# A change to a kernel

A Trainium2 kernel in Tile for eight cores. Each change is traced through the code before it is run; then its result is given, and at the end why.

## The inputs

From the reference program:

~~~python
kernel_name = 'mk_seq_preln_d1_jaxref_r8_11cc29'
~~~

The reference program's inputs, by name, type and shape, before any split over the cores:

~~~text
L0_attn_x: bfloat16 [4, 256, 512]
L0_attn_in_proj_w: bfloat16 [18560, 512]
L0_attn_conv_w: bfloat16 [10240, 1, 4]
L0_attn_conv_b: bfloat16 [10240]
L0_attn_dt_bias: bfloat16 [128]
L0_attn_A_log: bfloat16 [128]
L0_attn_D: bfloat16 [128]
L0_attn_norm_w: bfloat16 [8192]
L0_attn_out_proj_w: bfloat16 [512, 8192]
L0_ffn_w1: bfloat16 [1792, 512]
L0_ffn_w1_scale: bfloat16 [14, 4]
L0_ffn_w3: bfloat16 [1792, 512]
L0_ffn_w3_scale: bfloat16 [14, 4]
L0_ffn_w2: bfloat16 [512, 1792]
L0_ffn_w2_scale: bfloat16 [4, 14]
~~~

## The kernel

This version passes the check below. Lines that stand in the diff are not repeated here, as marked.

~~~python
import numpy as np
import ml_dtypes
import concourse.bass as bass
import concourse.tile as tile
from concourse import mybir
BF = mybir.dt.bfloat16
F32 = mybir.dt.float32
ACT = mybir.ActivationFunctionType
ALU = mybir.AluOpType
ENG = mybir.EngineType
GROUPS = [list(range(8))]
def input_shard_spec():
    ab = ("core_a", "core_b")
    abh = ("core_a", "core_b", "hbm")
    return {
        "L0_attn_dt_bias": (abh,),
        "L0_attn_A_log": (abh,),
        "L0_attn_D": (abh,),
        "L0_attn_norm_w": (abh,),
        "L0_attn_out_proj_w": (None, abh),
        "L0_ffn_w1": ("hbm", ab),
        "L0_ffn_w1_scale": ("hbm", ab),
        "L0_ffn_w3": ("hbm", ab),
        "L0_ffn_w3_scale": ("hbm", ab),
        "L0_ffn_w2": (ab, "hbm"),
        "L0_ffn_w2_scale": (ab, "hbm"),
    }
def kernel(tc, ins, outs):
    from contextlib import ExitStack
    nc = tc.nc
    V, S, PE, G, SY = nc.vector, nc.scalar, nc.tensor, nc.gpsimd, nc.sync
    x = ins["L0_attn_x"].rearrange("b (z p) d -> p (b z) d", p=128)
    w_in = ins["L0_attn_in_proj_w"]
    out = outs[0]
    es = ExitStack()
    with es:
        cst = es.enter_context(tc.tile_pool(name="cst", bufs=1))
        wk = es.enter_context(tc.tile_pool(name="wk", bufs=2))
        ps = es.enter_context(tc.tile_pool(name="ps", bufs=1, space=bass.MemoryType.PSUM))
        es.enter_context(tc.manual_schedule(engines={ENG.Activation, ENG.PE, ENG.DVE}))
        cnt = {}
        def mm(shape, dt, name):
            return ps.tile(shape, dt, name=name, tag="mm", bufs=3)
        pid = nc.partition_id()
        idn = np.zeros((128, 192), dtype=np.float32)
        idn[:, 0:128] = np.eye(128)
        idn[0:64, 128:192] = np.eye(64)
# ... lines 48 to 54 stand in the diff
                rm[64 + 16 * j + h, h, :] = -1
        cm[80:112, 384] = -1
        cm[96:112, 385] = -1
        jj = np.arange(64)[:, None]
        rm[0:64, :, :] = ((np.arange(256)[None, :] % 64) < jj)[:, None, :]
        rm[0] = 1
        lsa = NEG * ((np.arange(128)[None, :] % 64) == jj)
        lsa[0] = NEG * (np.arange(128) >= 64)
        lsb = NEG * ((np.arange(128)[None, :] - 64) == jj)
        lsb[0] = 0
        cm[0:64, 0:128] = lsa
        cm[0:64, 128:256] = lsb
        cm[:, 386:514] = np.triu(np.ones((128, 128)))
        cm[0, 514:578] = 1
# ... lines 69 to 78 stand in the diff
        SY.dma_start(out=xa[:, 0:2, :], in_=x[:, 0:2, :])
# ... lines 80 to 140 stand in the diff
        zer = cst.tile([128, 256], BF, name="zer")
        V.memset(zer[:], 1.0)
        ones = cst.tile([128, 1], BF, name="ones")
        G.memset(ones[:], 1.0)
        hps = [cst.tile([128, 2, 260], BF, name=f"hp{i}") for i in range(4)]
        for t in hps:
            G.memset(t[:, :, 0:4], 0.0)
        wdtT = cst.tile([128, 4, 128], BF, name="wdtT")
        V.memset(wdtT[:], 0.0)
        def rsqrt_eps(dst, src, mul):
            n, p = dst.shape[1], dst.shape[0]
            tmp = wk.tile([128, 8], F32, name="rs_tmp", bufs=3)
            V.tensor_scalar(out=tmp[0:p, 0:n], in0=src, scalar1=mul, scalar2=1e-5, op0=ALU.mult, op1=ALU.add)
            G.tensor_tensor(out=dst, in0=tmp[0:p, 0:n], in1=nhalf[0:p, 0:1].to_broadcast([p, n]), op=ALU.pow)
        xnT, lnst = {}, {}
        def ln_stat(b):
            mv = wk.tile([128, 2, 2], F32, name="mv")
            for z in range(2):
                st = wk.tile([128, 6], F32, name="bn_st")
                V.bn_stats(out=st[:], in_=xa[:, 2 * b + z, :])
                V.bn_aggr(out=mv[:, z, :], in_=st[:])
            rs = wk.tile([128, 2], F32, name="ln_rs")
            rsqrt_eps(rs[:], mv[:, :, 1], 1.0)
            lnst[b] = (mv, rs)
        def ln_x(b):
            mv, rs = lnst[b]
            xT = wk.tile([128, 4, 256], BF, name="xT", bufs=4)
            pt = mm([128, 4, 256], BF, "ptx")
            for z in range(2):
                xn = wk.tile([128, 512], BF, name="xn")
                V.tensor_scalar(out=xn[:], in0=xa[:, 2 * b + z, :], scalar1=mv[:, z, 0:1], scalar2=rs[:, z : z + 1], op0=ALU.subtract, op1=ALU.mult)
                for k in range(4):
                    PE.transpose(pt[:, k, 128 * z : 128 * z + 128], xn[:, 128 * k : 128 * k + 128], ident)
            if b % 2:
                S.copy(out=xT[:], in_=pt[:])
            else:
                V.tensor_copy(out=xT[:], in_=pt[:])
            xnT[b] = xT
        WT = cst.tile([128, 4, 2304], BF, name="WT")
        def wtrans(e2, eng):
            pt = mm([128, 4, 256], BF, "ptw")
            for k in range(4):
                for e in range(2):
                    if e2 < 5:
                        o_ = pt[:, k, :].rearrange("p (e a q) -> p a e q", e=2, a=2)[:, e]
                    else:
                        o_ = pt[:, k, 128 * e : 128 * e + 128]
                    PE.transpose(o_, wn[:, 2 * e2 + e, 128 * k : 128 * k + 128], ident)
            if eng is S:
# ... lines 190 to 217 stand in the diff
        tri = cmt[:, 386:514]
        LSt = [cst.tile([128, 4, 3, 128], BF, name=f"LSt{h}") for h in range(2)]
        for h in range(2):
            G.memset(LSt[h][64:128], 1.0)
            G.tensor_copy(out=LSt[h][0:64], in_=cmt[0:64, 0:384].rearrange("p (v s) -> p v s", v=3).unsqueeze(1).to_broadcast([64, 4, 3, 128]))
        dtts = {}
        up = lambda t: t[:].bitcast(BF).rearrange("p (t two) -> p t two", two=2)[:, :, 1]
        def dt_mm(half):
            pd = mm([128, 512], F32, "pd")
            for b in range(2):
                for k in range(4):
                    PE.matmul(pd[:, 256 * b : 256 * b + 256], lhsT=wdtT[:, k, :], rhs=xnT[2 * half + b][:, k, :], start=(b == 0 and k == 0), stop=(k == 3), skip_group_check=True)
            dt_ = wk.tile([128, 512], F32, name="dt_", bufs=1)
            S.activation(dt_[:], pd[:], ACT.Softplus, bias=par[:, 18:19])
            return dt_
        dtbs = {}
        def dt_a(half, dt_):
            V.tensor_scalar(out=dt_[:], in0=dt_[:], scalar1=0.0, scalar2=100.0, op0=ALU.max, op1=ALU.min)
            dtb = wk.tile([128, 512], BF, name="dtb", bufs=1)
            V.tensor_copy(out=dtb[:], in_=dt_[:])
            V.tensor_scalar(out=dt_[:], in0=dt_[:], scalar1=Acol[:, 0:1], scalar2=None, op0=ALU.mult)
            Ac = wk.tile([128, 512], F32, name="Ac", bufs=1)
            for b in range(2):
                V.tensor_tensor_scan(out=Ac[:, 256 * b : 256 * b + 256], data0=zer[:], data1=dt_[:, 256 * b : 256 * b + 256],
                                     initial=0.0, op0=ALU.mult, op1=ALU.add)
            V.scalar_tensor_tensor(out=dt_[:], in0=up(Ac), scalar=msk[:, 0:1], in1=Ac[:], op0=ALU.mult, op1=ALU.add)
            V.scalar_tensor_tensor(out=Ac[:], in0=up(dt_), scalar=msk[:, 1:2], in1=dt_[:], op0=ALU.mult, op1=ALU.add)
            dtbs[half] = (dtb, Ac)
        def dt_b(half):
            dtb, Ac = dtbs[half]
            LS = LSt[half]
            u = up(Ac)[64:112, :].rearrange("p (t s) -> p t s", t=4)
            for v in range(3):
                V.tensor_copy(out=LS[64:112, :, v, :], in_=u)
            pdt = mm([128, 4, 128], BF, "pdt")
            for tb in range(4):
                PE.transpose(pdt[:, tb, :], dtb[:, 128 * tb : 128 * tb + 128], ident)
            dtt = wk.tile([128, 4, 16], BF, name="dtt")
            V.tensor_copy(out=dtt[:], in_=pdt[:, :, 64:80])
            dtts[half] = dtt
        def r_dma(b):
            R, LS, bb = Rt[b % 2], LSt[b // 2], b % 2
            for j in range(3):
                SY.dma_start(out=R[112 + j : 113 + j, :, :], in_=LS[64 + 16 * j : 80 + 16 * j, 2 * bb : 2 * bb + 2, 0, :])
        hsTs, sgs, xchs = {}, {}, {}
        hpb = {}
        def proj(b, c0):
            pp = mm([128, 2, 256], F32, "pp")
            for i in range(2):
                c = c0 + i
                for k in range(4):
                    PE.matmul(pp[:, i, :], lhsT=WT[:, k, 128 * c : 128 * c + 128], rhs=xnT[b][:, k, :], start=(k == 0 and i == 0), stop=(k == 3), skip_group_check=True)
            return pp
        def a_proj(b, j):
            pp = proj(b, 2 * j)
            hp = hps[cnt.setdefault("hp", 0) % 4]
            cnt["hp"] += 1
            hpb[j] = hp
            if j % 2 == 0:
                V.tensor_copy(out=hp[:, :, 4:260], in_=pp[:])
            else:
                S.copy(out=hp[:, :, 4:260], in_=pp[:])
        def a_conv(b, js):
            hsT = hsTs[b]
            pcs = [ps.tile([128, 2, 256], F32, name=f"pc{a}", tag=f"pc{a}", bufs=1) for a in range(2)]
            for i, j in enumerate(js):
                for k in range(4):
                    for e in range(2):
                        for a in range(2):
                            PE.matmul(pcs[a][64 * e : 64 * e + 64, i, :], lhsT=dgw[64 * a : 64 * a + 64, 2 * j + e, k, :],
                                      rhs=hpb[j][64 * a : 64 * a + 64, e, 1 + k : 257 + k], start=(k == 0 and i == 0), stop=(k == 3), skip_group_check=True)
            for i, j in enumerate(js):
                for a in range(2):
                    c = 2 * j + a
                    S.activation(hsT[:, c, :], pcs[a][:, i, :], ACT.Silu, bias=par[:, 8 + c : 9 + c])
        def g_tile(b, j):
            pp = proj(b, 10 + 2 * j)
            S.activation(sgs[b][:, 2 * j : 2 * j + 2, :], pp[:], ACT.Silu)
        def xch_half(b, z):
            if z == 0:
                xchs[b] = wk.tile([128, 2, 16, 64], BF, name="xch", bufs=2)
            xch = xchs[b]
            pt = mm([128, 16, 64], BF, "ptx2")
            ptf = pt[:].rearrange("p h d -> p (h d)")
            for c in range(8):
                PE.transpose(ptf[:, 128 * c : 128 * c + 128], hsTs[b][:, 2 + c, 128 * z : 128 * z + 128], ident)
            V.tensor_tensor(out=xch[:, z], in0=pt[:], in1=dtts[b // 2][:, 2 * (b % 2) + z, :].unsqueeze(2).to_broadcast([128, 16, 64]), op=ALU.mult)
        def a_thunks(b):
            hsTs[b] = wk.tile([128, 10, 256], BF, name="hsT")
            sgs[b] = wk.tile([128, 8, 256], BF, name="sg")
            d = {f"P{j}": (lambda j=j: a_proj(b, j)) for j in range(5)}
            d.update(C01=lambda: a_conv(b, (0, 1)), C23=lambda: a_conv(b, (2, 3)), C4=lambda: a_conv(b, (4,)))
            d.update({f"G{j}": (lambda j=j: g_tile(b, j)) for j in range(4)})
            d.update({f"X{z}": (lambda z=z: xch_half(b, z)) for z in range(2)})
            return d
        def go(d, names):
            for n_ in names.split():
# ... lines 315 to 327 stand in the diff
        go(a0, "P2")
        go(a0, "C01")
        wtrans(4, S)
        mk_dgw(4)
        mk_dgw(5)
        go(a0, "P3")
        wtrans(5, V)
        mk_dgw(6)
        mk_dgw(7)
        go(a0, "P4 C23")
# ... lines 338 to 364 stand in the diff
        fl = lambda t: t[:].rearrange("p j f -> p (j f)")
        def prep_wo(c):
            pt = mm([128, 512], BF, "pto")
            for o in range(4):
                PE.transpose(pt[:, 128 * o : 128 * o + 128], won[:, o, 128 * c : 128 * c + 128], ident)
# ... lines 370 to 393 stand in the diff
            bb = b % 2
            hsT = hsTs[b]
            pcb = mm([128, 384], F32, "pcb")
            PE.matmul(pcb[:, 0:256], lhsT=hsT[:, 0, 0:128], rhs=hsT[:, 1, :], start=True, stop=True, skip_group_check=True)
            PE.matmul(pcb[:, 256:384], lhsT=hsT[:, 0, 128:256], rhs=hsT[:, 1, 128:256], start=False, stop=True, skip_group_check=True)
            cb0 = wk.tile([128, 256], BF, name="cb0")
            cb1 = wk.tile([128, 128], BF, name="cb1")
            V.tensor_tensor(out=cb0[:, 0:128], in0=pcb[:, 0:128], in1=tri, op=ALU.mult)
            V.tensor_copy(out=cb0[:, 128:256], in_=pcb[:, 128:256])
            V.tensor_tensor(out=cb1[:], in0=pcb[:, 256:384], in1=tri, op=ALU.mult)
            M0 = [wk.tile([128, 8, 256], BF, name="M0", bufs=2) for _ in range(2)]
            M1 = [wk.tile([128, 8, 128], BF, name="M1", bufs=2) for _ in range(2)]
            M0s[b], M1s[b] = M0, M1
            pend = None
            yield
            for q in range(2):
                hs8 = slice(8 * q, 8 * q + 8)
                for s in range(3):
                    E0 = wk.tile([128, 1024], BF, name="E0", bufs=3)
                    if s < 2:
                        Ev = E0[:].rearrange("p (h v l) -> p h v l", h=8, v=2)
                        for v in range(2):
                            l0 = 128 * s + 64 * v
                            pe_ = ps.tile([128, 8, 64], F32, name="pe_", tag="pe", bufs=2)
                            PE.matmul(pe_[:], lhsT=LS[0:115, 2 * bb + s, v, :], rhs=R[0:115, hs8, l0 : l0 + 64], start=True, stop=True)
                            S.activation(Ev[:, :, v, :], pe_[:], ACT.Exp)
                    else:
                        Ev = E0[:].rearrange("p (h l) -> p h l", h=8)
                        for i in range(2):
                            pe_ = ps.tile([128, 4, 128], F32, name="pe_", tag="pe", bufs=2)
                            PE.matmul(pe_[:], lhsT=LS[0:115, 2 * bb, 2, :], rhs=R[0:115, 8 * q + 4 * i : 8 * q + 4 * i + 4, 128:256], start=True, stop=True)
                            S.activation(Ev[:, 4 * i : 4 * i + 4, :], pe_[:], ACT.Exp)
                    if s == 0:
                        o_, c_ = M0[q][:, :, 0:128], cb0[:, 0:128]
                    elif s == 1:
                        o_, c_ = M1[q][:], cb1[:]
                    else:
                        o_, c_ = M0[q][:, :, 128:256], cb0[:, 128:256]
                    if pend:
                        pend()
                    pend = lambda o_=o_, c_=c_, E0=E0: V.tensor_tensor(out=o_, in0=E0[:].rearrange("p (h l) -> p h l", h=8), in1=c_.unsqueeze(1).to_broadcast([128, 8, 128]), op=ALU.mult)
                    if q == 1 and s == 2:
                        pend()
                    yield
        yrs = {}
        def y_thunks(b):
            hsT, sg, xch = hsTs[b], sgs[b], xchs[b]
            M0, M1 = M0s[b], M1s[b]
            g = sg
            pss = ps.tile([128, 2], F32, name="pss", tag="pss", bufs=1)
            def ss_mm(cp, g2):
                for i in range(2):
                    c = 2 * cp + i
                    for tb in range(2):
                        PE.matmul(pss[:, tb : tb + 1], lhsT=g2[:, i, 128 * tb : 128 * tb + 128], rhs=ones[:], start=(c == 0 and tb == 0), stop=(c == 7), skip_group_check=True)
            g2s = {}
            def y_(cp):
                py = ps.tile([128, 2, 256], F32, name="py", tag=f"pc{cp % 2}", bufs=1)
                for i in range(2):
                    c = 2 * cp + i
                    for hh in range(2):
                        PE.matmul(py[64 * hh : 64 * hh + 64, i, :], lhsT=dgD[:, c, 64 * hh : 64 * hh + 64], rhs=hsT[:, 2 + c, :], start=(i == 0), stop=False, skip_group_check=True)
                for i in range(2):
                    c = 2 * cp + i
                    for hh in range(2):
                        h = 2 * c + hh
                        PE.matmul(py[64 * hh : 64 * hh + 64, i, :], lhsT=xch[:, 0, h, :], rhs=M0[h // 8][:, h % 8, :], start=False, stop=False, skip_group_check=True)
                    for hh in range(2):
                        h = 2 * c + hh
                        PE.matmul(py[64 * hh : 64 * hh + 64, i, 128:256], lhsT=xch[:, 1, h, :], rhs=M1[h // 8][:, h % 8, :], start=False, stop=(i == 1), skip_group_check=True)
# ... lines 464 to 470 stand in the diff
                g2s[cp] = g2
            ysend = wk.tile([128, 2, 512], BF, name="ysend")
            rstd = wk.tile([128, 2], F32, name="rstd")
            def s_(cp):
                ss_mm(cp, g2s[cp])
                if cp == 3:
                    rsqrt_eps(rstd[:], pss[:], 1.0 / 1024.0)
            def o_(tb):
                po = mm([128, 512], F32, "po")
                for c in range(8):
                    PE.matmul(po[:], lhsT=g[:, c, 128 * tb : 128 * tb + 128], rhs=WoT[:, c, :], start=(c == 0), stop=(c == 7))
                V.tensor_scalar(out=ysend[:, tb, :], in0=po[:], scalar1=rstd[:, tb : tb + 1], scalar2=None, op0=ALU.mult)
            def send():
                yrt = cst.tile([128, 2, 512], BF, name=f"yr{b}")
                yr = yrt[:]
                with tc.collective(replica_groups=GROUPS, shared_outs=[yr], sems=1) as cc:
                    (recv,) = cc.sems
                    inc = cc.remote_dma_broadcast_einops(
                        yr.rearrange("q z f -> q (z f)").rearrange_multi_partition("(R p) f -> R p f", R=8),
                        ysend[:].rearrange("q z f -> q (z f)").rearrange_multi_partition("(S p) f -> S p f", S=8),
                        remote_sem=recv, rearrange="R S p f -> S R p f")
                    cc.wait_inc(recv, inc, acquire=[yr])
                yrs[b] = yr
            d = {f"Y{i}": (lambda i=i: y_(i)) for i in range(4)}
            d.update({f"S{i}": (lambda i=i: s_(i)) for i in range(4)})
            d.update({f"O{i}": (lambda i=i: o_(i)) for i in range(2)})
# ... lines 497 to 511 stand in the diff
            mv = wk.tile([128, 2], F32, name="mv2")
# ... lines 513 to 519 stand in the diff
            V.tensor_scalar(out=xn[0:T], in0=x2[0:T], scalar1=mv[0:T, 0:1], scalar2=rs[0:T, 0:1], op0=ALU.subtract, op1=ALU.mult)
            yield
# ... lines 522 to 569 stand in the diff
                for d in ds:
                    if n_ in d:
                        d[n_]()
                        break
                else:
                    raise KeyError(n_)
        def e_thunks(b):
            it = e_gen(b)
            d = {f"E{i}": (lambda: next(it, None)) for i in range(6)}
            d["CB"] = lambda: next(it)
# ... lines 580 to 622 stand in the diff
~~~

## The check

Each version is built for the chip and then run in the instruction-level simulator with its race detector on. The run must end, and the outputs must be finite and agree with the reference within bounds. A version can fail by a data race, a semaphore race, a deadlock, NaN or inf, wrong values, a read of memory that it has not written, or a refusal by the build. The simulator fills memory that was never written with NaN and refuses most reads of bytes that still belong to an earlier tile. Tile gives a tile its slot at its first write; tiles of one tag take their slots in the order in which the code first writes them, while other ready work may be reordered; a deadlock over slots is found when the kernel is built.

## Change 1, to the kernel above

~~~diff
--- before.py
+++ after.py
@@ -48,7 +48,7 @@
         idn[64:128, 128:192] = np.eye(64)
         ident_d = nc.inline_tensor(idn.astype(ml_dtypes.bfloat16), name="ident_c")
         NEG = -1.0e30
-        cm = np.zeros((128, 1282), dtype=np.float32)
+        cm = np.zeros((128, 962), dtype=np.float32)
         rm = np.zeros((112, 16, 256), dtype=np.float32)
         for j in range(3):
             for h in range(16):
@@ -69,10 +69,10 @@
         cm[1, 578:642] = 1
         for r in range(8):
             for p in range(16):
-                for t in range(6):
-                    cm[16 * r + p, 642 + 96 * t + 16 * t + p] = 1
+                for t in range(4):
+                    cm[16 * r + p, 642 + 64 * t + 16 * t + p] = 1
                 for t in range(2):
-                    cm[16 * r + p, 1218 + 32 * t + 16 * t + p] = 1
+                    cm[16 * r + p, 898 + 32 * t + 16 * t + p] = 1
         cm_d = nc.inline_tensor(cm.astype(ml_dtypes.bfloat16), name="cm_c")
         rm_d = nc.inline_tensor(rm.astype(ml_dtypes.bfloat16).reshape(112, 4096), name="rm_c")
         xa = cst.tile([128, 8, 512], BF, name="xa")
@@ -80,61 +80,60 @@
         idt = cst.tile([128, 192], BF, name="idt")
         G.dma_start(out=idt[:], in_=ident_d[:, :])
         ident, ident2 = idt[:, 0:128], idt[:, 128:192]
+        wn = cst.tile([128, 18, 512], BF, name="wn")
+        S.dma_start(out=wn[:, 0:2, :], in_=w_in[16384:18432].rearrange("(n g p) d -> g p n d", n=2, g=8)[bass.ds(pid, 1)].rearrange("g p n d -> (g p) n d"))
         wn_dt = cst.tile([16, 512], BF, name="wn_dt")
         S.dma_start(out=wn_dt[:], in_=w_in[bass.ds(pid * 16 + 18432, 16), :])
-        cwr = cst.tile([10, 2, 64, 4], BF, name="cwr")
-        cwd = ins["L0_attn_conv_w"]
-        cw_bc = cwd[8192:10240].rearrange("(a g e q) o k -> g e a q (o k)", a=2, g=8, e=2)
-        cw_hs = cwd[0:8192].rearrange("(g j a e q) o k -> g j e a q (o k)", g=8, j=4, a=2, e=2)
         SY.dma_start(out=xa[:, 2:4, :], in_=x[:, 2:4, :])
-        wn = cst.tile([128, 18, 512], BF, name="wn")
-        S.dma_start(out=wn[:, 0:2, :], in_=w_in[16384:18432].rearrange("(n g p) d -> g p n d", n=2, g=8)[bass.ds(pid, 1)].rearrange("g p n d -> (g p) n d"))
+        cwr = cst.tile([64, 128, 4], BF, name="cwr")
+        cwd = ins["L0_attn_conv_w"].rearrange("(n p) o k -> n p (o k)", p=128)
+        cwh = ins["L0_attn_conv_w"].rearrange("(j a p) o k -> j a p (o k)", a=2, p=128)
         for a in range(2):
-            S.dma_start(out=cwr[0:2, a], in_=cw_bc[bass.ds(pid, 1), :, a].rearrange("g e q k -> (g e) q k"))
-        cw_hs2 = cwd[0:8192].rearrange("(g j a e q) o k -> (g j) a e q (o k)", g=8, j=4, a=2, e=2)
-        for e in range(2):
-            for a in range(2):
-                (S, SY)[e].dma_start(out=cwr[2 + e : 10 : 2, a], in_=cw_hs2[bass.ds(pid * 4, 4), a, e])
+            S.dma_start(out=cwr[32 * a : 32 * a + 1], in_=cwd[bass.ds(pid + (64 + 8 * a), 1), :, :])
+            S.dma_start(out=cwr[32 * a + 1 : 32 * a + 5], in_=cwh[bass.ds(pid * 4, 4), a])
         rows = cst.tile([20, 128], BF, name="rows")
         V.memset(rows[:], 0.0)
         cb = ins["L0_attn_conv_b"]
-        S.dma_start(out=rows[8:10, :], in_=cb[8192:10240].rearrange("(a g q) -> g a q", a=2, g=8)[bass.ds(pid, 1)].rearrange("g a q -> (g a) q"))
-        S.dma_start(out=rows[10:18, :], in_=cb.rearrange("(n p) -> n p", p=128)[bass.ds(pid * 8, 8), :])
+        G.dma_start(out=rows[8:10, :], in_=cb[8192:10240].rearrange("(a g q) -> g a q", a=2, g=8)[bass.ds(pid, 1)].rearrange("g a q -> (g a) q"))
+        G.dma_start(out=rows[10:18, :], in_=cb.rearrange("(n p) -> n p", p=128)[bass.ds(pid * 8, 8), :])
         for i, nm in enumerate(("dt_bias", "A_log")):
             G.dma_start(out=rows[18 + i : 19 + i, 64:112].rearrange("o (j h) -> o j h", j=3), in_=ins[f"L0_attn_{nm}"].rearrange("(o h) -> o h", o=1).unsqueeze(1).to_broadcast([1, 3, 16]))
         G.dma_start(out=rows[0:8, :], in_=ins["L0_attn_norm_w"].rearrange("(n p) -> n p", p=128))
-        def ld_w(eng, t0, n, base):
-            eng.dma_start(out=wn[:, t0 : t0 + n, :], in_=w_in[bass.ds(pid * 1024 + base, 128 * n), :].rearrange("(n p) d -> p n d", p=128))
-        ld_w(SY, 2, 2, 8192)
-        ld_w(SY, 4, 2, 8192 + 256)
-        ld_w(S, 6, 2, 8192 + 512)
-        ld_w(SY, 8, 2, 8192 + 768)
-        ld_w(S, 10, 4, 0)
-        ld_w(SY, 14, 4, 512)
+        def ld_w(t0, n, base):
+            SY.dma_start(out=wn[:, t0 : t0 + n, :], in_=w_in[bass.ds(pid * 1024 + base, 128 * n), :].rearrange("(n p) d -> p n d", p=128))
+        ld_w(2, 2, 8192)
+        ld_w(4, 2, 8192 + 256)
+        ld_w(6, 2, 8192 + 512)
+        ld_w(8, 2, 8192 + 768)
+        ld_w(10, 4, 0)
+        ld_w(14, 4, 512)
+        cmt = cst.tile([128, 962], BF, name="cmt")
+        SY.dma_start(out=cmt[:], in_=cm_d[:, :])
         SY.dma_start(out=xa[:, 4:8, :], in_=x[:, 4:8, :])
-        cmt = cst.tile([128, 1282], BF, name="cmt")
-        G.dma_start(out=cmt[:], in_=cm_d[:, :])
         d28 = cst.tile([2, 8], BF, name="d28")
-        G.dma_start(out=d28[:], in_=ins["L0_attn_D"].rearrange("(c h) -> h c", h=2))
+        SY.dma_start(out=d28[:], in_=ins["L0_attn_D"].rearrange("(c h) -> h c", h=2))
         Rt = [cst.tile([128, 16, 256], BF, name=f"Rt{h}") for h in range(2)]
         for h in range(2):
             SY.dma_start(out=Rt[h][0:112].rearrange("p h l -> p (h l)"), in_=rm_d[:, :])
         won = cst.tile([128, 4, 1024], BF, name="won")
         SY.dma_start(out=won[:], in_=ins["L0_attn_out_proj_w"].rearrange("(n p) i -> p n i", p=128))
-        w1n = cst.tile([128, 7, 128], BF, name="w1n")
+        w1a = cst.tile([128, 4, 128], BF, name="w1a")
+        w1b = cst.tile([128, 3, 128], BF, name="w1b")
         w3n = cst.tile([128, 7, 128], BF, name="w3n")
         w2n = cst.tile([128, 7, 128], BF, name="w2n")
-        SY.dma_start(out=w1n[:], in_=ins["L0_ffn_w1"].rearrange("(n p) d -> p n d", p=128))
+        w1v = ins["L0_ffn_w1"].rearrange("(n p) d -> p n d", p=128)
+        SY.dma_start(out=w1a[:], in_=w1v[:, 0:4, :])
+        SY.dma_start(out=w1b[:], in_=w1v[:, 4:7, :])
         SY.dma_start(out=w3n[:], in_=ins["L0_ffn_w3"].rearrange("(n p) d -> p n d", p=128))
         SY.dma_start(out=w2n[:], in_=ins["L0_ffn_w2"].rearrange("o (n f) -> o n f", n=7))
         scl = cst.tile([128, 3, 7], BF, name="scl")
         for i, nm in enumerate(("w1", "w3", "w2")):
             SY.dma_start(out=scl[:, i, :], in_=ins[f"L0_ffn_{nm}_scale"].rearrange("a b -> (a b)").partition_broadcast(128))
-        NT = (6, 2)
-        xo = [cst.tile([16 * NT[h], 512], BF, name=f"xo{h}") for h in range(2)]
+        NT, T0 = (4, 2, 2), (0, 4, 6)
+        xo = [cst.tile([16 * NT[h], 512], BF, name=f"xo{h}") for h in range(3)]
         xr = ins["L0_attn_x"].rearrange("b (z r p) d -> (b z) r p d", z=2, r=8)
         for t in range(8):
-            h, u = (0, t) if t < 6 else (1, t - 6)
+            h, u = (0, t) if t < 4 else (t // 2 - 1, t % 2)
             SY.dma_start(out=xo[h][16 * u : 16 * u + 16, :], in_=xr[t, bass.ds(pid, 1), :, :].rearrange("r p d -> (r p) d"))
         nhalf = cst.tile([128, 1], F32, name="nhalf")
         G.memset(nhalf[:], -0.5)
@@ -190,28 +189,35 @@
                 S.copy(out=WT[:, :, 256 * e2 : 256 * e2 + 256], in_=pt[:])
             else:
                 V.tensor_copy(out=WT[:, :, 256 * e2 : 256 * e2 + 256], in_=pt[:])
+        warm = mm([128, 256], F32, "warm")
+        for i in range(26):
+            PE.matmul(warm[:], lhsT=zer[:, 0:128], rhs=zer[:], start=True, stop=True)
         ln_stat(0)
+        ln_x(0)
+        wtrans(0, V)
         ln_stat(1)
         ptd = mm([128, 4, 16], BF, "ptd")
         for k in range(4):
             PE.transpose(ptd[:, k, :], wn_dt[:, 128 * k : 128 * k + 128], idt[0:16, 0:16])
-        ln_x(0)
-        wtrans(0, S)
+        wtrans(1, S)
+        ptr = mm([128, 68], BF, "ptr")
+        for k in range(4):
+            for a in range(2):
+                for e in range(2):
+                    c0 = 20 + 12 * k + 6 * e
+                    PE.transpose(ptr[64 * a : 64 * a + 64, c0 : c0 + 5], cwr[32 * a : 32 * a + 5, 64 * e : 64 * e + 64, k], idt[32 * a : 32 * a + 5, 32 * a : 32 * a + 5])
+        PE.transpose(ptr[:, 0:20], rows[:], idt[0:20, 0:20])
+        par = cst.tile([128, 68], F32, name="par")
+        V.tensor_copy(out=par[:, 0:20], in_=ptr[:, 0:20])
+        V.tensor_copy(out=par[:, 20:68].rearrange("p (n j) -> p n j", j=6)[:, :, 0:5], in_=ptr[:, 20:68].rearrange("p (n j) -> p n j", j=6)[:, :, 0:5])
         for j in range(3):
             V.tensor_copy(out=wdtT[:, :, 64 + 16 * j : 80 + 16 * j], in_=ptd[:])
-        ptr = mm([128, 64], BF, "ptr")
-        for k in range(4):
-            PE.transpose(ptr[:, 20 + 10 * k : 30 + 10 * k], cwr[:, :, :, k].rearrange("c a q -> c (a q)"), idt[0:10, 0:10])
-        PE.transpose(ptr[:, 0:20], rows[:], idt[0:20, 0:20])
-        par = cst.tile([128, 64], F32, name="par")
-        V.tensor_copy(out=par[:, 0:60], in_=ptr[:, 0:60])
         dgw = cst.tile([128, 10, 4, 64], BF, name="dgw")
         def mk_dgw(c):
             V.tensor_tensor(out=dgw[:, c], in0=ident2.unsqueeze(1).to_broadcast([128, 4, 64]),
-                            in1=par[:, 20 + c : 60 : 10].unsqueeze(2).to_broadcast([128, 4, 64]), op=ALU.mult)
+                            in1=par[:, 20 + 6 * (c % 2) + c // 2 : 68 : 12].unsqueeze(2).to_broadcast([128, 4, 64]), op=ALU.mult)
         Acol = cst.tile([128, 1], F32, name="Acol")
         S.activation(Acol[:], par[:, 19:20], ACT.Exp)
-        ln_x(1)
         V.tensor_scalar(out=Acol[:], in0=Acol[:], scalar1=-1.0, scalar2=None, op0=ALU.mult)
         msk = cst.tile([128, 2], F32, name="msk")
         G.tensor_copy(out=msk[:], in_=cmt[:, 384:386])
@@ -315,13 +321,13 @@
                 d[n_]()
         A = {0: a_thunks(0)}
         a0 = A[0]
-        wtrans(1, V)
         mk_dgw(0)
         mk_dgw(1)
         go(a0, "P0")
         wtrans(2, S)
         mk_dgw(2)
         mk_dgw(3)
+        ln_x(1)
         go(a0, "P1")
         dt0 = dt_mm(0)
         wtrans(3, V)
@@ -338,27 +344,21 @@
         wtrans(6, S)
         mk_dgw(8)
         mk_dgw(9)
-        go(a0, "G0 C4")
+        go(a0, "G0")
         dt_a(0, dt0)
         wtrans(7, V)
-        go(a0, "G1")
+        go(a0, "G1 C4")
         wtrans(8, S)
         dt_b(0)
         r_dma(0)
         r_dma(1)
-        go(a0, "G2")
-        ln_stat(2)
-        ln_stat(3)
-        go(a0, "G3 X0 X1")
-        ln_x(2)
-        ln_x(3)
+        go(a0, "G2 G3")
         pdc = mm([128, 8], F32, "pdc")
         PE.matmul(pdc[:], lhsT=cmt[0:2, 514:642], rhs=d28[:], start=True, stop=True)
         dcol = cst.tile([128, 8], F32, name="dcol")
         V.tensor_copy(out=dcol[:], in_=pdc[:])
         dgD = cst.tile([128, 8, 128], BF, name="dgD")
         WoT = cst.tile([128, 8, 512], BF, name="WoT")
-        F1 = []
         F3 = cst.tile([128, 8, 896], BF, name="F3")
         F2X = cst.tile([128, 7168], BF, name="F2X", tag="wn")
         F2 = F2X[:, 0:7168].rearrange("p (r f) -> p r f", r=8)
@@ -370,24 +370,22 @@
             V.tensor_scalar(out=WoT[:, c, :], in0=pt[:], scalar1=par[:, c : c + 1], scalar2=None, op0=ALU.mult)
             V.tensor_scalar(out=dgD[:, c, :], in0=ident, scalar1=dcol[:, c : c + 1], scalar2=None, op0=ALU.mult)
         def prep_t(i):
-            t = (w1n, w3n, w2n)[i]
             pt = mm([128, 7, 128], BF, "ptf")
-            for j in range(7):
-                PE.transpose(pt[:, j, :], t[:, j, :], ident)
-            V.tensor_tensor(out=t[:], in0=pt[:], in1=scl[:, i, :].unsqueeze(2).to_broadcast([128, 7, 128]), op=ALU.mult)
-        def prep_f32():
-            with tc.collective(replica_groups=GROUPS, shared_outs=[F3[:], F2], sems=1) as cc:
+            srcs = ((w1a, 0, 4), (w1b, 4, 7)) if i == 0 else (((w3n, w2n)[i - 1], 0, 7),)
+            for t, j0, j1 in srcs:
+                for j in range(j0, j1):
+                    PE.transpose(pt[:, j, :], t[:, j - j0, :], ident)
+            for t, j0, j1 in srcs:
+                V.tensor_tensor(out=t[:], in0=pt[:, j0:j1, :], in1=scl[:, i, j0:j1].unsqueeze(2).to_broadcast([128, j1 - j0, 128]), op=ALU.mult)
+        F1 = []
+        def prep_f():
+            F1.append(cst.tile([128, 8, 512], BF, name="F1a", tag="xa"))
+            F1.append(cst.tile([128, 8, 384], BF, name="F1b", tag="won"))
+            pairs = ((F1[0][:], w1a), (F1[1][:], w1b), (F3[:], w3n), (F2, w2n))
+            with tc.collective(replica_groups=GROUPS, shared_outs=[p[0] for p in pairs], sems=1) as cc:
                 (recv,) = cc.sems
-                n = cc.remote_dma_broadcast_einops(F3[:], fl(w3n), remote_sem=recv, repeat="R p f -> S p R f")
-                n += cc.remote_dma_broadcast_einops(F2, fl(w2n), remote_sem=recv, repeat="R p f -> S p R f")
-                cc.wait_inc(recv, n, acquire=[F3[:], F2])
-        def prep_f1():
-            f1 = cst.tile([128, 8, 896], BF, name="F1", tag="WT")
-            F1.append(f1)
-            with tc.collective(replica_groups=GROUPS, shared_outs=[f1[:]], sems=1) as cc:
-                (recv,) = cc.sems
-                n = cc.remote_dma_broadcast_einops(f1[:], fl(w1n), remote_sem=recv, repeat="R p f -> S p R f")
-                cc.wait_inc(recv, n, acquire=[f1[:]])
+                n = sum(cc.remote_dma_broadcast_einops(d_, fl(t), remote_sem=recv, repeat="R p f -> S p R f") for d_, t in pairs)
+                cc.wait_inc(recv, n, acquire=[p[0] for p in pairs])
         M0s, M1s = {}, {}
         def e_gen(b):
             R, LS = Rt[b % 2], LSt[b // 2]
@@ -464,7 +462,7 @@
                 gc = g[:, 2 * cp : 2 * cp + 2, :]
                 V.tensor_tensor(out=gc, in0=py[:], in1=sg[:, 2 * cp : 2 * cp + 2, :], op=ALU.mult)
                 g2 = wk.tile([128, 2, 256], BF, name="g2", bufs=3)
-                if b < 3 and cp < 3:
+                if b < 3 and cp % 2 == 0:
                     G.tensor_tensor(out=g2[:], in0=gc, in1=gc, op=ALU.mult)
                 else:
                     V.tensor_tensor(out=g2[:], in0=gc, in1=gc, op=ALU.mult)
@@ -497,15 +495,14 @@
             d["SEND"] = send
             return d
         osl = out.rearrange("b (z r p) d -> (b z) p r d", z=2, r=8)
-        F2v = F2.rearrange("p (o h) (j f) -> p o h j f", h=2, j=7)
-        def ffn_gen(half):
-            nt = NT[half]
+        def ffn_gen(part):
+            nt = NT[part]
             T = 16 * nt
             px = mm([T, 512], F32, "px")
-            PE.matmul(px[:], lhsT=idt[0:T, 0:T], rhs=xo[half][:], start=True, stop=False)
+            PE.matmul(px[:], lhsT=idt[0:T, 0:T], rhs=xo[part][:], start=True, stop=False)
             for u in range(nt):
-                t = 6 * half + u
-                c0 = (642 + 96 * u, 1218 + 32 * u)[half]
+                t = T0[part] + u
+                c0 = 642 + 64 * u if part == 0 else 898 + 32 * u
                 PE.matmul(px[:], lhsT=cmt[:, c0 : c0 + T], rhs=yrs[t // 2][:, t % 2, :], start=False, stop=(u == nt - 1))
             st = wk.tile([128, 6], F32, name="bn_st")
             V.bn_stats(out=st[0:T], in_=px[:])
@@ -513,7 +510,7 @@
             V.bn_aggr(out=mv[0:T], in_=st[0:T])
             rs = wk.tile([128, 2], F32, name="ln_rs")
             rsqrt_eps(rs[0:T, 0:1], mv[0:T, 1:2], 1.0)
-            x2 = wk.tile([128, 512], F32, name="x2", tag=("dt_", "Ac")[half], bufs=1)
+            x2 = wk.tile([128, 512], F32, name="x2", tag=("dt_", "Ac", "dt_")[part], bufs=1)
             V.tensor_copy(out=x2[0:T], in_=px[:])
             yield
             xn = wk.tile([128, 512], BF, name="xn")
@@ -522,48 +519,48 @@
             ptx = mm([128, 4, T], BF, "ptx")
             for k in range(4):
                 PE.transpose(ptx[:, k, :], xn[0:T, 128 * k : 128 * k + 128], idt[0:T, 0:T])
-            x2T = wk.tile([128, 4, T], BF, name=f"x2T{half}", bufs=1)
+            x2T = wk.tile([128, 4, T], BF, name=f"x2T{part}", bufs=1)
             V.tensor_copy(out=x2T[:], in_=ptx[:])
             yield
-            hT = wk.tile([128, 14, T], BF, name=f"hT{half}", bufs=1)
-            for (a0, a1) in (((0, 5), (5, 10), (10, 14)), ((0, 7), (7, 14)))[half]:
+            hT = wk.tile([128, 14, T], BF, name=f"hT{part}", bufs=1)
+            for (a0, a1) in ((0, 7), (7, 14)):
                 n = a1 - a0
                 pg = mm([128, n, T], F32, "pg")
                 pu = mm([128, n, T], F32, "pu")
-                for (p_, F_) in ((pg, F1[0]), (pu, F3)):
+                for p_ in (pg, pu):
                     for j in range(n):
-                        f = a0 + j
                         for k in range(4):
-                            PE.matmul(p_[:, j, :], lhsT=F_[:, 2 * k + f // 7, 128 * (f % 7) : 128 * (f % 7) + 128], rhs=x2T[:, k, :], start=(j == 0 and k == 0), stop=(k == 3), skip_group_check=True)
+                            if p_ is pu:
+                                lw = F3[:, 2 * k + a0 // 7, 128 * j : 128 * j + 128]
+                            elif j < 4:
+                                lw = F1[0][:, 2 * k + a0 // 7, 128 * j : 128 * j + 128]
+                            else:
+                                lw = F1[1][:, 2 * k + a0 // 7, 128 * (j - 4) : 128 * (j - 4) + 128]
+                            PE.matmul(p_[:, j, :], lhsT=lw, rhs=x2T[:, k, :], start=(j == 0 and k == 0), stop=(k == 3), skip_group_check=True)
                 sgl = wk.tile([128, 512], BF, name="sgl")
                 sv = sgl[:, 0 : n * T].rearrange("p (n t) -> p n t", n=n)
                 S.activation(sv, pg[:], ACT.Silu)
                 V.tensor_tensor(out=hT[:, a0:a1, :], in0=pu[:], in1=sv, op=ALU.mult)
                 yield
-            om = wk.tile([T, 512], BF, name=f"om{half}", bufs=1)
-            if half == 0:
-                pf = mm([T, 4, 128], F32, "pf")
+            om = wk.tile([T, 512], BF, name=f"om{part}", tag=f"om{part % 2}", bufs=1)
+            pf = mm([128, 4, T], F32, "pf")
+            for o in range(4):
                 for fb in range(14):
-                    PE.matmul(pf[:], lhsT=hT[:, fb, :], rhs=F2v[:, :, fb // 7, fb % 7, :], start=(fb == 0), stop=(fb == 13))
-                V.tensor_tensor(out=om[:], in0=pf[:].rearrange("p o f -> p (o f)"), in1=x2[0:T], op=ALU.add)
-            else:
-                pf = mm([128, 4, T], F32, "pf")
-                for o in range(4):
-                    for fb in range(14):
-                        PE.matmul(pf[:, o, :], lhsT=F2[:, 2 * o + fb // 7, 128 * (fb % 7) : 128 * (fb % 7) + 128], rhs=hT[:, fb, :], start=(o == 0 and fb == 0), stop=(fb == 13), skip_group_check=True)
-                yT = wk.tile([128, 4, T], BF, name="yT", bufs=1)
-                V.tensor_copy(out=yT[:], in_=pf[:])
-                pfo = mm([T, 512], F32, "pfo")
-                for o in range(4):
-                    PE.matmul(pfo[:, 128 * o : 128 * o + 128], lhsT=yT[:, o, :], rhs=ident, start=(o == 0), stop=True, skip_group_check=True)
-                V.tensor_tensor(out=om[:], in0=pfo[:], in1=x2[0:T], op=ALU.add)
-            oall = cst.tile([T, 8, 512], BF, name=f"oall{half}", tag=("won", "xa")[half])
+                    PE.matmul(pf[:, o, :], lhsT=F2[:, 2 * o + fb // 7, 128 * (fb % 7) : 128 * (fb % 7) + 128], rhs=hT[:, fb, :], start=(o == 0 and fb == 0), stop=(fb == 13), skip_group_check=True)
+            yT = wk.tile([128, 4, T], BF, name=f"yT{part}", bufs=1)
+            V.tensor_copy(out=yT[:], in_=pf[:])
+            yield
+            pfo = mm([T, 512], F32, "pfo")
+            for o in range(4):
+                PE.matmul(pfo[:, 128 * o : 128 * o + 128], lhsT=yT[:, o, :], rhs=ident, start=(o == 0), stop=True, skip_group_check=True)
+            V.tensor_tensor(out=om[:], in0=pfo[:], in1=x2[0:T], op=ALU.add)
+            oall = cst.tile([T, 8, 512], BF, name=f"oall{part}", tag=("WT", "Rt0", "Rt1")[part])
             with tc.collective(replica_groups=GROUPS, shared_outs=[oall[:]], sems=1) as cc:
                 (recv,) = cc.sems
                 inc = cc.remote_dma_broadcast_einops(oall[:], om[:], remote_sem=recv, repeat="R p f -> S p R f")
                 cc.wait_inc(recv, inc, acquire=[oall[:]])
             for u in range(nt):
-                SY.dma_start(out=osl[6 * half + u], in_=oall[16 * u : 16 * u + 16, :, :])
+                SY.dma_start(out=osl[T0[part] + u], in_=oall[16 * u : 16 * u + 16, :, :])
             yield
         def seq(names, *ds):
             for n_ in names.split():
@@ -580,43 +577,59 @@
             return d
         wo = {f"W{c}": (lambda c=c: prep_wo(c)) for c in range(8)}
         wo.update({f"F{i}": (lambda i=i: prep_t(i)) for i in range(3)})
-        wo["FB"] = prep_f32
+        E = {}
         A[1] = a_thunks(1)
-        seq("CB E0 P0 W0 W1 E1 W2 W3 E2 P1 W4 E3 W5 E4 W6 E5 W7", e_thunks(0), A[1], wo)
+        E[0] = e_thunks(0)
+        seq("P0 CB E0 X0 W0 E1 X1 W1 E2 P1 W2 E3 W3 E4 W4 E5 W5", {k_: a0[k_] for k_ in ("X0", "X1")}, E[0], A[1], wo)
+        ln_stat(2)
+        seq("P2 C01 W6 P3 W7", A[1], wo)
+        ln_x(2)
+        ln_stat(3)
+        seq("P4 C23 G0", A[1])
+        ln_x(3)
+        seq("G1 C4 G2 G3 X0", A[1])
         dt1 = dt_mm(1)
-        seq("P2 C01 F0 P3 F1 P4 C23 F2 G0 C4 G1 G2", A[1], wo)
-        prep_f32()
-        dt_a(1, dt1)
-        dt_b(1)
-        r_dma(2)
-        seq("G3 X0", A[1])
-        E = {}
+        ffn = [ffn_gen(p) for p in range(3)]
+        def nx(p, n=1):
+            for _ in range(n):
+                next(ffn[p], None)
         for b in range(1, 4):
-            A[b + 1] = a_thunks(b + 1) if b < 3 else {"P0": lambda: None, "P1": lambda: None}
+            last = b == 3
+            if not last:
+                A[b + 1] = a_thunks(b + 1)
             E[b] = e_thunks(b)
+            Yb = y_thunks(b - 1)
+            Z = {"P0": lambda: nx(0, 1), "P1": lambda: nx(0, 1)} if last else A[b + 1]
             seq("CB E0", E[b])
-            Yb = y_thunks(b - 1)
             go(A[b], "X1")
-            seq("Y0 E1 Y1 P0 E2 Y2 S0 E3 Y3 S1 S2 P1 E4 S3 O0 E5 O1 SEND", A[b + 1], E[b], Yb)
+            seq("Y0 P0 E1 Y1 E2 Y2 S0 E3 Y3 S1 P1 E4 S2 S3 O0 E5 O1 SEND", Z, E[b], Yb)
             if b == 1:
+                dt_a(1, dt1)
+                seq("P2 C01 F0 P3 F1", A[2], wo)
+                dt_b(1)
+                r_dma(2)
                 r_dma(3)
-            if b < 3:
-                seq("P2 C01 P3 P4 C23 G0 C4 G1 G2 X0 G3", A[b + 1])
+                seq("F2 P4 C23 G0 G1 C4 G2 G3 X0", A[2], wo)
+                prep_f()
             if b == 2:
-                prep_f1()
-        Y3, f0, f1_ = y_thunks(3), ffn_gen(0), ffn_gen(1)
+                seq("P2 C01", A[3])
+                nx(0)
+                seq("P3 P4", A[3])
+                nx(0)
+                seq("C23 G0", A[3])
+                nx(0)
+                seq("G1 C4", A[3])
+                nx(0)
+                seq("G2", A[3])
+                nx(0)
+                seq("G3 X0", A[3])
+        Y3 = y_thunks(3)
         go(Y3, "Y0 Y1 S0 Y2 S1 Y3 S2")
-        next(f0)
+        nx(1)
         go(Y3, "S3 O0")
-        next(f0)
+        nx(1)
         go(Y3, "O1 SEND")
-        next(f0)
-        next(f0)
-        next(f1_)
-        next(f0)
-        next(f0)
-        next(f1_)
-        next(f1_)
-        next(f0)
-        for _ in f1_:
-            pass
+        nx(1, 3)
+        nx(2)
+        nx(1, 2)
+        nx(2, 9)
~~~

### Trace

1. Hunks in order.
   - `cm`/`cmt` shrink from 1282 to 962 columns, with selectors at 642+64t and 898+32t.
   - `cwr` becomes [64,128,4], with rows at 32a. `wn` loads earlier, bias rows move to the `G` queue, and `cmt` and `d28` move to `SY`.
   - `w1n` splits into `w1a`/`w1b`. `xo` becomes three tiles.
   - `warm` adds 26 matmuls on tag `mm`. `ptr` and `par` become 68 wide and `mk_dgw` is re-indexed.
   - `ln_x`, `C4` and `X0/X1` move.
   - `prep_f` replaces two collectives; F1a takes tag `xa` and F1b tag `won`.
   - `g2` engines change. `ffn_gen` has three parts; `oall` takes tags WT/Rt0/Rt1.
   - The driver order is rewritten.

2. Selectors. Part 0 has T=64 and u=0..3, so its last slice is 834:898. Parts 1 and 2 have T=32 and u=0,1, ending at 962. Filled columns 642+64t+16t+p and 898+32t+16t+p match `c0`. `xo` gets t=0..3 in tile 0, t=4,5 in tile 1 and t=6,7 in tile 2, each fully written. Closed.

3. Convolution weights: do the rows match? Old channel for B/C is 8192+1024a+128g+64e+q; block `pid + (64 + 8*a)` of 128 gives the same. `cwh[pid*4+j, a]` gives 1024g+256j+128a+p, also the same. Column `20+12k+6e+j` is read by `20 + 6*(c%2) + c//2 : 68 : 12` with c=2j+e. For c=0 that is 20,32,44,56; for c=5 it is 28,40,52,64; for c=9 it is 30,42,54,66. All match.

4. Does a five-element bf16 transpose spoil a neighbour? The Trainium skill's PSUM page says 2-byte transposes write pairs, and an odd count zeroes the next half-word. `c0` is even, so pairs are aligned; the zero lands at c0+5, inside the six-column group. The copy takes `0:5`, so nothing reads it. Closed.

5. Array placement of the same transposes: which row and column tiles? Input `cwr[32*a : 32*a+5, ...]` starts at partition 0 or 32; output `ptr[64*a : 64*a+64, ...]` starts at 0 or 64. So a=0 is row tile 0 into quadrants 0-1 and a=1 is row tile 32 into quadrants 2-3, both in `ptr`'s one bank. First trip k=0: row 0, row 0, row 32, row 32. The middle trip k=2 repeats this. Row tiles alternate, but their quadrants stay disjoint.

6. The last trip, k=3, a=1, e=1, writes columns 62..66 from row tile 32 into partitions 64-127. The next PE line is `PE.transpose(ptr[:, 0:20], rows[:], idt[0:20, 0:20])`: K=20 from row tile 0, into all 128 partitions of the same bank, quadrants 2-3 included. Does anything separate them? No read lies between; the first read is the later `V.tensor_copy(out=par[:, 0:20], ...)`. Both are on PE, so the order is queue order. The Trainium skill's TensorE page has instructions on differing row groups overlap, a few ns apart, and its PSUM page reports that TensorE writes from different row tiles into one bank × quadrant collide, measured within one tiling mode. Tile orders two TensorE writes by the queue alone, which is not enough across row tiles. The widths here are 64 and 128 columns, so the measured case is not matched exactly; AWS's statement on that page covers different row tiles in one bank generally. By contrast `a_conv` gives each row half its own tile, `pcs[a]`. The suspicion stays open as a bank conflict.

7. Correction of scope: the old `ptr` code used `cwr` at partitions 0..9 and `rows` at 0..19, hence row tile 0 only. The pair is therefore new. `px` mixes a K=64 or K=32 tile at row 0 with K=128, which shares row group 0 rather than using disjoint row groups.

8. Is `warm` safe? `zer` is written by `V.memset` first; [128,256] F32 is 1 KiB, and the slot frees after PE finishes. Slots at `ptr` are ptd, ptw1, ptr; the slot reused belongs to `wtrans(0, V)`, whose V copy precedes the `par` copies. Closed.

9. Space. Forming the total: `cst` about 132800 B and `wk` about 79328 B, together 212128. Rounding small tiles to 32 B adds about 448, giving 212576 under about 212,800 (about 208 KiB). Growth is xo +1024, yT +768, par +16, cmt −640. It fits, barely.

10. Does E1 deadlock on M0? In `Y0 P0 E1 Y1`, V's pending write to the new `M0[0]` waits for Y1's reads of the old one. PE reaches Y1 without V: the `pe` slots are freed by `S`, and P0's copy stands before that V write. E4 touches `M0[1]` after Y3. Closed.

11. Halo, `hsT` and `xch`. C4 of block 0 reads `hps[0]`; block 1's P3 reuses it later. `hsT(2)` is first written at A[2]'s C01, after Y(0) and O(0). X0 of block 2 follows `dt_b(1)`. `r_dma(3)` follows E[1]. Closed.

12. FFN parts. Seven yields each: part 0 gets five calls at b=2, then P0 and P1 at b=3. Part 1 gets 1+1+3+2, and part 2 gets 1+9. `yrs[0..1]` exist at b=2, `yrs[2]` after b=3, `yrs[3]` before `nx(2)`. x2 tag `dt_` is free after part 0's `om`. pg is 7·64·4 = 1792 B, one bank.

13. Reused slots. F1a follows ln_x(3), F1b follows W7, and oall0 follows A[3]'s G3, the last reader of WT. oall1 and oall2 follow E[2] and E[3]. Index `2*k + a0//7` with j<4 or j-4 matches the w1 split. Closed.

14. Weighing: indices, slots and ordering close. What stays open is step 6, a back-to-back TensorE pair from row tiles 32 and 0 into quadrants 2-3 of one bank, with queue order alone. It occurs early, on every run. The doubt is whether the change of tiling width separates the pair. The forecast is a PSUM bank conflict.

Verdict before the run: it fails with a data race (chance of passing: 45 in 100).

### Result

The version passed the check.

## Why change 1 passed

A near version was refused by the build:

~~~text
ValueError: Not enough space for pool "wk" with 78.65625 kb per partition, max_allocated=0 in MemoryType.SB. There was 77.9375 kb per partition left
Pool allocated at kernel.py:44
~~~

From that version to this one:

~~~diff
--- before.py
+++ after.py
@@ -201,13 +201,14 @@
             PE.transpose(ptd[:, k, :], wn_dt[:, 128 * k : 128 * k + 128], idt[0:16, 0:16])
         wtrans(1, S)
-        ptr = mm([128, 64], BF, "ptr")
+        ptr = mm([128, 68], BF, "ptr")
         for k in range(4):
-            pk = ptr[:, 20 + 10 * k : 30 + 10 * k].rearrange("p (j e) -> p j e", e=2)
             for a in range(2):
                 for e in range(2):
-                    PE.transpose(pk[64 * a : 64 * a + 64, :, e], cwr[32 * a : 32 * a + 5, 64 * e : 64 * e + 64, k], idt[32 * a : 32 * a + 5, 32 * a : 32 * a + 5])
+                    c0 = 20 + 12 * k + 6 * e
+                    PE.transpose(ptr[64 * a : 64 * a + 64, c0 : c0 + 5], cwr[32 * a : 32 * a + 5, 64 * e : 64 * e + 64, k], idt[32 * a : 32 * a + 5, 32 * a : 32 * a + 5])
         PE.transpose(ptr[:, 0:20], rows[:], idt[0:20, 0:20])
-        par = cst.tile([128, 64], F32, name="par")
-        V.tensor_copy(out=par[:, 0:60], in_=ptr[:, 0:60])
+        par = cst.tile([128, 68], F32, name="par")
+        V.tensor_copy(out=par[:, 0:20], in_=ptr[:, 0:20])
+        V.tensor_copy(out=par[:, 20:68].rearrange("p (n j) -> p n j", j=6)[:, :, 0:5], in_=ptr[:, 20:68].rearrange("p (n j) -> p n j", j=6)[:, :, 0:5])
         for j in range(3):
             V.tensor_copy(out=wdtT[:, :, 64 + 16 * j : 80 + 16 * j], in_=ptd[:])
@@ -215,5 +216,5 @@
         def mk_dgw(c):
             V.tensor_tensor(out=dgw[:, c], in0=ident2.unsqueeze(1).to_broadcast([128, 4, 64]),
-                            in1=par[:, 20 + c : 60 : 10].unsqueeze(2).to_broadcast([128, 4, 64]), op=ALU.mult)
+                            in1=par[:, 20 + 6 * (c % 2) + c // 2 : 68 : 12].unsqueeze(2).to_broadcast([128, 4, 64]), op=ALU.mult)
         Acol = cst.tile([128, 1], F32, name="Acol")
         S.activation(Acol[:], par[:, 19:20], ACT.Exp)
@@ -542,5 +543,5 @@
                 V.tensor_tensor(out=hT[:, a0:a1, :], in0=pu[:], in1=sv, op=ALU.mult)
                 yield
-            om = wk.tile([T, 512], BF, name=f"om{part}", bufs=1)
+            om = wk.tile([T, 512], BF, name=f"om{part}", tag=f"om{part % 2}", bufs=1)
             pf = mm([128, 4, T], F32, "pf")
             for o in range(4):
~~~

The tightest place is SBUF space. The build stopped the near version because pool "wk" needed 78.65625 kb and 77.9375 kb was left, a shortage of 0.71875 kb, or 736 bytes.

The line that cures it is `om = wk.tile([T, 512], BF, name=f"om{part}", tag=f"om{part % 2}", bufs=1)`. A row of 512 bf16 elements is 1024 bytes per partition. Without the tag, three names make three slots. With it, parts 0 and 2 share one, so `wk` falls to 77.65625 kb. `par` grows from 64 to 68 F32, 16 bytes or 32 if padded, so about 256 to 272 bytes remain. The rule comes from the message, and the tag rule from the code and Tile.

Sharing is safe in the printed order. Part 0 takes five steps at `b == 2` and two through `P0` and `P1`, so its `om` is written and sent before part 2 starts. Tile makes part 2's write wait for that send.

The near version's stepped transpose output `pk[..., :, e]` would also misplace elements by the Trainium skill's PSUM page, which says such transposes write aligned pairs. That is not run, as the build stopped first. Here `c0` is even, and the zeroed sixth column is skipped by `[:, :, 0:5]`.

The trace in hindsight. Step 6, and with it the forecast in step 14, went wrong. It turned `PE.transpose(ptr[:, 0:20], rows[:], idt[0:20, 0:20])` after the row-32 transposes into a bank conflict. The PSUM page's measured collision is between row tiles of one tiling mode. The printed shapes give output widths of 64 and then 128 partitions, which the step noticed and then set aside. AWS's wider sentence does warn of different row tiles, so the pass shows only that the checker reported nothing and leaves the chip unsettled.

Step 9 reached the right side and itemised the growth, but it gave the pool totals without items. From the message, `wk` is 79520 bytes here, against its 79328 before rounding. By the message the margin is about 256 to 272 bytes. It also never named the shared `om` tag that makes the sum fit, though step 1 and the `ffn_gen` hunk invited it.

To carry over. When a change splits a stage into more parts with per-part tile names, add each new name's bytes per partition and check which tags let finished parts share a slot. Before forecasting a row-tile collision, compare both matmuls' tile shapes with the case that was measured, and let a mismatch lower the forecast.
